# A change to a kernel

A Trainium2 kernel in raw Bass. Each change is traced through the code before it is run; then its result is given, and at the end why.

## The inputs

From the reference program:

~~~python
kernel_name = 'mk_decoder_preln_d2_seqx_r8_137bc7'
~~~

The reference program's inputs, by name, type and shape:

~~~text
x: float32 [2, 256, 128]
ctx_768: float32 [2, 512, 96]
L0_attn_mask: bool [256, 256]
L0_attn_Wq: float32 [128, 128]
L0_attn_Wk: float32 [128, 128]
L0_attn_Wv: float32 [128, 128]
L0_attn_Wout: float32 [128, 128]
L0_xattn_Wq: float32 [128, 512]
L0_xattn_Wk: float32 [96, 512]
L0_xattn_Wv: float32 [96, 512]
L0_xattn_Wout: float32 [512, 128]
L0_xattn_bout: float32 [128]
L0_ffn_g_info: float32 [12, 2, 128]
L0_ffn_W_qkv: float32 [128, 384]
L0_ffn_W_proj: float32 [128, 128]
L0_ffn_b_proj: float32 [128]
L1_attn_Wq: float32 [128, 128]
L1_attn_Wk: float32 [128, 128]
L1_attn_Wv: float32 [128, 128]
L1_attn_Wbeta: float32 [128, 16]
L1_attn_Wg: float32 [128, 128]
L1_attn_Wout: float32 [128, 128]
L1_attn_ln_g: float32 [128]
L1_attn_ln_b: float32 [128]
L1_xattn_Wq: float32 [128, 1024]
L1_xattn_Wk: float32 [96, 1024]
L1_xattn_Wv: float32 [96, 1024]
L1_xattn_Wo: float32 [1024, 128]
L1_xattn_bo: float32 [128]
L1_ffn_W_fc: float32 [512, 128]
L1_ffn_ln_w: float32 [512]
L1_ffn_ln_b: float32 [512]
L1_ffn_W_proj: float32 [128, 512]
~~~

## The kernel

This version passes the check below. Parts that the changes do not touch are left out, as marked.

~~~python
from contextlib import ExitStack
import numpy as np
import concourse.bass as bass
from concourse import mybir
ALU = mybir.AluOpType
ACT = mybir.ActivationFunctionType
AX = mybir.AxisListType.X
F32 = mybir.dt.float32
F16 = mybir.dt.float16
P = 128
B = 2
S = 256
T = B * S
NT = T // P
D = 128
# ... lines 16 to 18 left out
REG = 5
H16 = 16
LN_EPS = 1e-5
LN_EXP = "natural_log_exp_and_others"
BIG = 32768.0
ROWS, MAXROW, POSROW, NEGROW = 99, 96, 97, 98
# ... lines 25 to 31 stand in the diff
    c[:, C_ID:C_ID + P] = np.eye(P)
    c[:, C_NQ] = -1.0 * (p // 32 == 1)
    c[:, C_NK] = -1.0 * (p // 32 == 2)
    half = np.zeros((P, NCH), np.float16)
    for j in range(8):
# ... lines 37 to 43 stand in the diff
AT = {unit: a for a, unit in enumerate(UNITS)}
SCALE = {"A": 8 ** -0.5, "F": 8 ** -0.5, "X": 64 ** -0.5, "Y": 64 ** -0.5}
SMALL = [a for a, (p, b, u) in enumerate(UNITS) if p in "AF"]
WIDE = [a for a, (p, b, u) in enumerate(UNITS) if p in "XY"]
NORM = {"A": 0, "X": 1, "F": 2, "Y": 4}
BANKED = ("cT", "kq", "k", "q", "v", "v8", "max", "turn", "zT", "out", "xT", "cq", "cs", "rs", "rt", "rv", "rz",
# ... lines 50 to 52 left out
class Order:
    def __init__(self):
        self.jobs, self.open, self.ended = [], [], None
    def add(self, *jobs):
        self.jobs += jobs
# ... lines 58 to 79 left out
def plan():
    o = Order()
    def mx(a, first=0, end=4):
        return [("max", a, i) for i in range(first, end)]
    def turn(a):
        return [("turn", a, 0)]
    def prep(a):
        return [("q" if a_wide(a) else "kq", a, 0)]
    def key(a):
        return [("k", a, 0)]
    def values(p, b, first, end):
        each = 1 if p == "X" else 2
        return [("v", (p, b), i) for i in range(first * each, end * each)]
# ... lines 93 to 103 left out
    def norm(n, b):
        return [("ln1", n, b), ("ln2", n, b)]
    def rooted(kind, *at):
# ... lines 107 to 113 stand in the diff
        6: prep(A1 + 1) + mx(A1, 2), 7: turn(A1) + mx(A1 + 1, 0, 2)})
    run("A", 1, {
        1: [("zT", 0, 0)], 2: [("out", 0, 0)] + norm(1, 0)[:1], 3: norm(1, 0)[1:] + [("xT", 1, 0)], 4: [("res", 1, 0)],
# ... lines 117 to 127 left out
    o.add(*values("Y", 0, 1, 2), den, *values("Y", 0, 2, 3)[:1], ("out", 1, 1), *norm(2, 1),
          *values("Y", 0, 2, 3)[1:], ("xT", 2, 1), ("cq", 0, 1), *values("Y", 0, 3, 4), ("cr", 0, 1),
# ... lines 130 to 143 stand in the diff
          *step(0, 5, *key(Y0 + 1)), ("ln2", 3, 1), *step(0, 6, ("xT", 3, 1)), *step(0, 7, *key(Y0 + 2)), ("dp", 1, 0),
          ("do", 0, 0), ("dv1", 0, 0), ("dp", 1, 1), ("dv2", 0, 0), ("dp", 1, 2), ("dy", 0, 0), ("dn", 1, 0), ("dw", 0, 0), *norm(4, 0),
# ... lines 146 to 161 left out
ORDERS = {name: ORDER for name in ("sp", "pool", "pe", "act", "dve")}
BANK = {job: n for n, job in enumerate(job for job in ORDERS["pe"] if job[0] in BANKED)}
# ... lines 164 to 175 left out
def decoder(nc, g, cf, ch, out):
    with ExitStack() as ctx:
        def sb(name, shape, dt=F32):
            return ctx.enter_context(nc.sbuf_tensor(name, shape, dt))
        sems = {}
        def sem(name):
            if name not in sems:
                sems[name] = ctx.enter_context(nc.semaphore(name))
            return sems[name]
        cst = sb("cst", [P, NCF])
        csth = sb("csth", [P, NCH], F16)
        ident = cst[:, C_ID:C_ID + P]
# ... lines 188 to 203 left out
        wx = {p: sb(f"w_{p}", [P, 3, 2, 128 * COUNT[p]], F16) for p in "XY"}
# ... lines 205 to 208 left out
        wo8 = {p: sb(f"wo_{p}", [P, D]) for p in "AF"}
        wo2 = {p: sb(f"wo_{p}", [P, COUNT[p], D]) for p in "XY"}
        wdo = sb("wdo", [P, D])
        bias_out = {p: sb("bias_" + p, [P, D]) for p in "XFY"}
        lng = sb("lng", [P, D])
        lnb = sb("lnb", [P, D])
        qg = sb("qg", [P, D])
# ... lines 216 to 221 left out
        Kr = sb("Kr", [P, B, 4, S], F16)
        Qr = sb("Qr", [P, B, 3, 4, S], F16)
# ... lines 224 to 234 left out
        znT = sb("znT", [P, B, S])
        rd8 = sb("rd8", [P, 2, 2, 4])
# ... lines 237 to 246 stand in the diff
        kqn = sb("kqn", [P, B, 3, 4 * H16])
# ... lines 248 to 253 stand in the diff
            if i < 8:
                return V8[:].rearrange("p t h c -> p (t h c)")[:, i * S:(i + n) * S]
            return Qr[:].bitcast(F32).rearrange("p b u j s -> p (b u j s)")[:, (i - 8) * S:(i - 8 + n) * S]
        early, late = R0[:], zn[:].rearrange("p u t -> p (u t)")
        raw = {}
# ... lines 259 to 275 left out
        simrow = room(0, 15, 2)[0:1, :].rearrange("p (b s) -> p b s", b=B)
        cls_q = room(0, 8, 2).bitcast(F16)[0:1, :].rearrange("p (c b s) -> p c b s", c=2, b=B)
        cls_k = room(0, 10, 2).bitcast(F16)[0:1, :].rearrange("p (c b s) -> p c b s", c=2, b=B)
# ... lines 279 to 284 stand in the diff
        n_var = nth("dve", "ln1", "dv1", "ev1")
        n_norm = nth("act", "ln1", "dv1", "ev1")
# ... lines 287 to 289 left out
        def consumed(engine, *job):
            engine.wait_ge(sem(f"aux_free{BANK[job] % 3}"), BANK[job] // 3 + 1)
        def free(ins, job):
            ins.then_inc(sem(f"aux_free{BANK[job] % 3}"), 1)
        def bank(job):
            return AUX[:, BANK[job] % 3, :]
# ... lines 296 to 307 left out
        def hidden(b, t):
            return R0[:, (8 * b + 2 * t) * S:(8 * b + 2 * t + 2) * S]
# ... lines 310 to 313 left out
        def _(sp):
            def load(dst, src, name):
                sp.dma_start(dst, src).then_inc(sem(name), 16)
            def bcast(v):
                return v.unsqueeze(0).to_broadcast([P, v.shape[0]])
            def rows(a):
                p, b, u = UNITS[a]
                consumed(sp, "turn", a, 0)
                if a_wide(a):
                    sp.dma_start(Q12[64:65, w_at[a] % 3, 2:4, :], mrow[0:2, a % 2, :]).then_inc(sem(f"rows{a % 2}"), 16)
# ... lines 324 to 326 left out
            def place_keys(a):
# ... lines 328 to 330 left out
                for dst, src in ((K1[64:128, r, 0, :], K1[0:64, r, 0, :]), (K1[0:64, r, 1, :], K1[64:128, r, 1, :]),
                                 (K2[0:64, r, 0, :], Kl[0:64, e, :]), (K2[0:64, r, 1, :], Kl[64:128, e, :])):
                    sp.dma_start(dst, src).then_inc(sem(f"placed_k{e}"), 16)
            def place_queries(a):
                i = w_at[a]
                r, e = i % 3, i % 2
                consumed(sp, "q", a, 0)
                sp.dma_start(Q12[0:64, r, 1:4:2, :], Q12[64:128, r, 2, :].unsqueeze(1).to_broadcast([64, 2, S]))\
                    .then_inc(sem(f"placed_q{e}"), 16)
                for h in range(2):
                    sp.dma_start(Q12[64:128, r, h, :], Ql[64 * h:64 * h + 64, e, :]).then_inc(sem(f"placed_q{e}"), 16)
# ... lines 342 to 352 stand in the diff
                load(raw[n], g[n], "wa_in")
            load(x[:, 2:4, :], g["x"][1].rearrange("(t p) d -> p t d", p=P), "x_in1")
            load(ctx_tok, g["ctx"].rearrange("b (t p) d -> p (b t) d", p=P), "ctx_in")
# ... lines 356 to 378 stand in the diff
                    sp.wait_ge(sem("k2_set"), 1)
                if kind == "turn":
                    rows(i)
                elif kind == "k":
# ... lines 383 to 388 stand in the diff
                    consumed(sp, "out", 1, 1)
                    load(wfc.rearrange("p (a d) -> p a d", a=4), g["f_Wfc"].rearrange("(a p) d -> p a d", p=P), "wf_in")
                    load(wpj, g["f_Wpj"], "wf_in")
                    load(lnw1, bcast(g["f_lnw"]), "wf_in")
                    load(lnb1, bcast(g["f_lnb"]), "wf_in")
                elif kind == "eo":
                    consumed(sp, "eo", i, 0)
                    sp.dma_start(out[i].rearrange("(t p) d -> p t d", p=P), x[:, 2 * i:2 * i + 2, :]).then_inc(sem("out_done"), 16)
            sp.wait_ge(sem("out_done"), 32)
        @block.gpsimd
        def _(pool):
            done = {}
            def alone(ins, name):
                done[name] = done.get(name, 0) + 1
                ins.then_inc(sem(name), 1)
                pool.wait_ge(sem(name), done[name])
# ... lines 405 to 408 left out
            for n, at in (("c0_Wv", WV), ("c0_Wk", WK), ("c0_Wq", WQ)):
                nc.gpsimd.tensor_tensor(at["X", 1], raw[n], at["X", 0], ALU.subtract).then_inc(sem("x_split"), 1)
# ... lines 411 to 415 left out
            pool.wait_ge(sem("wm_in"), 16)
# ... lines 417 to 420 left out
            pool.wait_ge(sem("wd_in"), 16 * 5)
# ... lines 422 to 424 left out
            pool.wait_ge(sem("wy_in"), 48)
# ... lines 426 to 440 left out
            for job in ORDERS["pool"]:
# ... lines 442 to 444 left out
                elif kind == "dn":
                    consumed(pool, "dp", i, 2)
                    pool.wait_ge(sem("vec_in"), 16 * 6)
                    by_tok = lambda r: r.rearrange("p (t d) -> p t d", t=2)
# ... lines 449 to 458 stand in the diff
            def three(dst, left, right, start=True, stop=True):
                (lh, ll), (rh, rl) = left, right
# ... lines 461 to 465 left out
            def xT(b, t=None):
# ... lines 467 to 487 left out
            def values(a, k, half):
                p, b, u = UNITS[a]
                c = chunk(a, k)
                pe.wait_ge(sem("exp_done"), n_exp["sc", a, (k, half)])
                if k == 0 and half == 0 and a >= 2:
                    pe.wait_ge(sem("norm_done"), a - 1)
                if not a_wide(a):
                    if half == 0:
                        return
                    if k == 0:
                        consumed(pe, "v8", NORM[p], b)
                    for j in range(4):
                        last = mm(ACC[32 * j:32 * j + 32, a % 2, 0:S], V8[:, 2 * b + k, 4 * u + j, :],
                                  Pr[:, c % 3, j * S:(j + 1) * S], start=(k == 0), stop=(k == 1), tile_position=(0, 32 * j))
                else:
                    if u == 0 and half == 0:
                        for i in range(2 * k, 2 * k + 2):
                            for n in range(COUNT[p] // 4):
                                consumed(pe, "v", (p, b), i * (COUNT[p] // 4) + n)
                    for h in range(2):
                        last = mm(ACC[64 * h:64 * h + 64, a % 2, 0:S],
                                  V[:, b * 4 + 2 * k + half, (2 * u + h) * 64:(2 * u + h + 1) * 64],
                                  Pr[:, c % 3, (2 * half + h) * S:(2 * half + h + 1) * S],
                                  start=(k == 0 and half == 0), stop=(k == 1 and half == 1), tile_position=(0, 64 * h))
                if half == 1:
                    last.then_inc(sem("values_done"), 1)
# ... lines 514 to 525 left out
            def banked(job):
# ... lines 527 to 562 left out
                elif kind == "v":
                    p, b = i
                    t, half = divmod(j, COUNT[p] // 4)
                    consumed(pe, "cT", b, 0)
                    pe.wait_ge(sem("x_split" if p == "X" else "y_split"), 1)
# ... lines 568 to 575 left out
                elif kind == "max":
# ... lines 577 to 579 left out
                    if a_wide(i):
# ... lines 581 to 583 left out
                        r = w_at[i] % 3
                        last = mm(dst, Q12[:, r, e, rows], K1[:, r, e, :], start=True, stop=True)
                    else:
# ... lines 587 to 593 stand in the diff
                        for m in range(2):
                            last = mm(dst[:, m * S:(m + 1) * S], Qr[0:n, b, u % 3, 2 * e + m, rows], Kr[0:n, b, u, :],
                                      start=True, stop=True)
# ... lines 597 to 602 left out
                elif kind == "zT":
                    if i == 2:
                        pe.wait_ge(sem("merged"), j + 1)
                    else:
                        pe.wait_ge(sem("norm_done"), AT["A", j, 3] + 1)
# ... lines 608 to 610 left out
                elif kind == "out":
                    p = "AXF Y"[i]
                    pe.wait_ge(sem("wo_in"), 16 * 5)
                    if p in "AF":
                        consumed(pe, "zT", i, j)
                        for t in range(2):
# ... lines 617 to 625 stand in the diff
                    consumed(pe, "xT", 2, j)
                    pe.wait_ge(sem("f_split"), 1)
                    w = [WR["F", "q", h][:, :, 0, :] for h in range(2)]
                    for t in range(2):
                        last = three(dst[:, t * P:(t + 1) * P].rearrange("p (u c) -> p u c", u=4), xT(j, t), w)
                elif kind == "cs":
                    pe.wait_ge(sem("sim_done"), j + 1)
# ... lines 633 to 658 stand in the diff
                    for u in range(4):
                        last = nc.tensor.transpose(dst[0:REG, u * P:(u + 1) * P], Zreg[:, u, :], ident)
                elif kind == "dp":
                    consumed(pe, "xT", 3, i)
                    pe.wait_ge(sem("d_split"), 5)
                    for m, n in enumerate(("kq", "v", "g")[j]):
                        size = WD[n, 0].shape[1]
                        for t in range(2):
                            at = 2 * m * P + t * size
# ... lines 668 to 683 left out
                    pe.wait_ge(sem("d_sum"), 7 * i + 7)
# ... lines 685 to 719 left out
                last.then_inc(sem("aux_ready"), 1)
# ... lines 721 to 735 left out
        def _(act):
            A = nc.scalar.activation
            def exponentials(a, k, half):
# ... lines 739 to 742 left out
                if c >= 3 and half == 0:
                    act.wait_ge(sem("values_done"), c - 2)
                    before, k0 = divmod(c - 3, 2)
# ... lines 746 to 755 left out
            for job in ORDERS["act"]:
# ... lines 757 to 768 left out
                        A(W8["A", 0][:], raw["a_Wv"], ACT.Identity).then_inc(sem("a_high"), 1)
# ... lines 770 to 772 left out
                            A(at["X", 0], raw[n], ACT.Identity).then_inc(sem("x_high"), 1)
                elif kind == "cT":
                    act.wait_ge(sem("aux_ready"), n + 1)
                    A(ctxh[:, i * SC:(i + 1) * SC], src[0:DC, :], ACT.Identity).then_inc(sem("ctx_high"), 1)
                elif kind == "xT":
                    act.wait_ge(sem("aux_ready"), n + 1)
                    A(xh[:, j, :], src[:, 0:S], ACT.Identity).then_inc(sem("x_turned"), 1)
                elif kind == "kq":
# ... lines 781 to 783 left out
                    act.wait_ge(sem("aux_ready"), n + 1)
                    A(hi[0:MAXROW + 1, e, :, :].rearrange("p m s -> p (m s)"), src[0:MAXROW + 1, :], ACT.Identity).then_inc(sem("high_done"), 1)
                elif kind in ("k", "q"):
# ... lines 787 to 789 left out
                    act.wait_ge(sem("aux_ready"), n + 1)
                    dst = K1[:, w % 3, :, :] if kind == "k" else Q12[:, w % 3, 0:3:2, :]
                    cols = SC if kind == "k" else S
                    A(dst, src[:, 0:cols].unsqueeze(1).to_broadcast([P, 2, cols]), ACT.Identity).then_inc(sem("high_done"), 1)
                elif kind == "v":
                    p, b = i
                    t, half = divmod(j, COUNT[p] // 4)
                    act.wait_ge(sem("aux_ready"), n + 1)
                    free(A(V[:, 4 * b + t, half * 512:(half + 1) * 512], src, ACT.Identity), job)
                elif kind == "v8":
                    act.wait_ge(sem("v8_set"), 1)
                    act.wait_ge(sem("aux_ready"), n + 1)
                    free(A(V8[:, 2 * j:2 * j + 2, :, :].rearrange("p t h c -> p (t h) c")[:, :, 0:8],
                           src[:, 0:S].rearrange("p (a d) -> p a d", d=8), ACT.Identity), job)
                elif kind == "turn":
                    if i >= 2:
                        rows_sent(act, i - 2)
                    act.wait_ge(sem("aux_ready"), n + 1)
                    hu = 2 if a_wide(i) else 4
                    free(A(mrow[0:hu, i % 2, :], src[0:hu, 0:S], ACT.Identity, scale=-1.0), job)
                elif kind == "zc":
                    act.wait_ge(sem("values_done"), 2 * i + 2)
                    if i >= 2:
                        act.wait_ge(sem("norm_done"), i - 1)
                    A(Zs[:, i % 2, 0:S], ACC[:, i % 2, 0:S], ACT.Identity).then_inc(sem("z_copied"), 1)
                elif kind == "den":
                    act.wait_ge(sem("den_ready"), i + 1)
                    if i >= 2:
                        act.wait_ge(sem("norm_done"), i - 1)
                    A(Zs[:, i % 2, 0:S], ACC[:, i % 2, S:2 * S], ACT.Ln).then_inc(sem("den_ln"), 1)
                    act.wait_ge(sem("den_ln"), n_dens[i])
                    A(Zs[:, i % 2, S:2 * S], Zs[:, i % 2, 0:S], ACT.Exp, scale=-1.0).then_inc(sem("den_inverted"), 1)
# ... lines 822 to 825 left out
                elif kind == "zT":
                    act.wait_ge(sem("aux_ready"), n + 1)
# ... lines 828 to 831 left out
                elif kind == "cq":
                    act.wait_ge(sem("aux_ready"), n + 1)
                    A(squares[j], src[:, 0:S], ACT.Square).then_inc(sem("cq_squares"), 1)
                elif kind == "cr":
# ... lines 836 to 843 stand in the diff
                    free(A(room(i, 2, 2), src, ACT.Identity), job)
                elif kind == "dp" and j == 2:
                    act.wait_ge(sem("aux_ready"), n + 1)
                    each = src[:, 0:2 * (D + H16)].rearrange("p (t c) -> p t c", t=2)
                    A(beta[:, i, :].rearrange("p (t h) -> p t h", t=2), each[:, :, D:D + H16], ACT.Exp, scale=-1.0).then_inc(sem("d_ebeta"), 1)
                    gate = room(i, 4).rearrange("p (t d) -> p t d", t=2)
                    A(gate, each[:, :, 0:D], ACT.Exp, scale=-1.0).then_inc(sem("d_egate"), 1)
                    act.wait_ge(sem("d_egate"), 3 * i + 1)
                    A(gate, gate, ACT.Ln, bias=1.0).then_inc(sem("d_egate"), 1)
                    act.wait_ge(sem("d_egate"), 3 * i + 2)
                    A(gate, gate, ACT.Exp, scale=-1.0).then_inc(sem("d_egate"), 1)
# ... lines 855 to 857 left out
                elif kind == "dt":
                    act.wait_ge(sem("aux_ready"), n + 1)
                    if j == 0:
                        A(room(i, 15).bitcast(F16), src, ACT.Identity).then_inc(sem("d_high"), 1)
# ... lines 862 to 870 stand in the diff
                elif kind == "dv1":
                    act.wait_ge(sem("var_done"), n_var[job])
                    t = slice(2 * i, 2 * i + 2)
                    inverse_root(rstd[:, t], rt1[:, t], rt2[:, t], n_roots[job]).then_inc(sem("root_done"), 1)
                elif kind == "dy":
                    act.wait_ge(sem("aux_ready"), n + 1)
                    free(A(room(i, 9), src[:, 0:S], ACT.Identity), job)
# ... lines 878 to 888 stand in the diff
                    inverse_root(rstd[:, t], rt1[:, t], rt2[:, t], n_roots[job]).then_inc(sem("root_done"), 1)
                elif kind == "et":
                    act.wait_ge(sem("aux_ready"), n + 1)
                    A(hidden_half(i, j, 0), src, ACT.Identity).then_inc(sem("h_high"), 1)
        @block.vector
        def _(dve):
            v = nc.vector
            steps = [0]
            def then(ins):
                steps[0] += 1
                ins.then_inc(sem("dve_step"), 1)
                dve.wait_ge(sem("dve_step"), steps[0])
# ... lines 901 to 919 left out
            def norm(a):
                p, b, u = UNITS[a]
                if not a_wide(a):
                    dve.wait_ge(sem("den_ready"), a + 1)
                    z = ACC[:, a % 2, S:2 * S].rearrange("p (t j c) -> p t j c", t=2, j=4)
                    r = rd8[:, a % 2, :, :]
                    then(v.reciprocal(r, z[:, :, :, 8]))
                    v.tensor_tensor(zt[:, 2 * b:2 * b + 2, 4 * u:4 * u + 4, :], z[:, :, :, 0:8],
                                    r.unsqueeze(3).to_broadcast([P, 2, 4, 8]), ALU.mult).then_inc(sem("norm_done"), 1)
                    return
                if a == WIDE[0]:
                    dve.wait_ge(sem("y_split"), 3)
                    dve.wait_ge(sem("d_split"), 5)
                dst, t, r = zn[:, u, tokens(b)], Zs[:, a % 2, 0:S], Zs[:, a % 2, S:2 * S]
                dve.wait_ge(sem("den_inverted"), w_at[a] + 1)
                then(v.tensor_tensor(t, ACC[:, a % 2, S:2 * S], r, ALU.mult))
# ... lines 936 to 956 stand in the diff
            over = lambda r: r.unsqueeze(2).to_broadcast([P, r.shape[1], 8])
            for job in ORDERS["dve"]:
# ... lines 959 to 961 left out
                if kind == "split" and i == 0:
                    for n, w in enumerate("kq"):
                        dve.wait_ge(sem("a_high"), n + 1)
                        v.tensor_tensor(WR["A", w, 1], raw["a_W" + w].rearrange("p (u c) -> p u c", u=4).unsqueeze(2)
                                        .to_broadcast([P, 4, 4, 32]), WR["A", w, 0], ALU.subtract).then_inc(sem("a_split"), 1)
                    dve.wait_ge(sem("a_high"), 3)
                    v.tensor_tensor(W8["A", 1][:], raw["a_Wv"], W8["A", 0][:], ALU.subtract).then_inc(sem("a_split"), 1)
# ... lines 969 to 980 left out
                elif kind == "res":
# ... lines 982 to 985 left out
                    else:
                        dve.wait_ge(sem("vec_in"), 16 * 6)
                        bias = bias_out["AXF Y"[i]]
                        then(v.tensor_tensor(own, own, bias[:].unsqueeze(1).to_broadcast([P, 2, D]), ALU.add))
                elif kind == "xT":
                    dve.wait_ge(sem("x_turned"), n_xn["ln2", i, j])
                    free(v.tensor_tensor(xl[:, j, :], src[:, 0:S], xh[:, j, :], ALU.subtract), job)
                elif kind == "kq":
# ... lines 994 to 996 left out
                    v.scalar_tensor_tensor(qn[0:MAXROW + 1, e, :], hi[0:MAXROW + 1, e, 1, :], cst[0:MAXROW + 1, C_NQ:C_NQ + 1],
                                           src[0:MAXROW + 1, S:2 * S], ALU.mult, ALU.add).then_inc(sem("qn_done"), 1)
# ... lines 999 to 1001 left out
                    dve.wait_ge(sem("qn_done"), n_mask[job])
                    v.tensor_tensor(Qr[0:MAXROW + 1, b, u % 3, :, :],
                                    qn[0:MAXROW + 1, e, :].unsqueeze(1).to_broadcast([MAXROW + 1, 4, S]), blocks,
                                    ALU.mult).then_inc(sem("masked"), 1)
                    if p == "F":
# ... lines 1007 to 1013 stand in the diff
                    if kind == "k":
                        free(v.tensor_tensor(Kl[:, e, :], src, K1[:, w_at[i] % 3, 0, :], ALU.subtract), job)
# ... lines 1016 to 1032 left out
                elif kind == "gq1":
                    dve.wait_ge(sem("vec_in"), 16 * 6)
                    then(v.tensor_tensor(room(0, 14)[:, 0:D], qg[:], qg[:], ALU.mult))
                    v.tensor_reduce(gn[:, 0, :], heads(room(0, 14)[:, 0:D]), AX, ALU.add).then_inc(sem("gq_sums"), 1)
                elif kind == "gq2":
# ... lines 1038 to 1040 left out
                    v.tensor_tensor(heads(qg[:]), heads(qg[:]), over(gn[:, 2, :]), ALU.mult).then_inc(sem("gq_done"), 1)
                elif kind == "cq":
# ... lines 1043 to 1047 left out
                    v.tensor_reduce(n2[:, j, 0, :], heads(squares[j]), AX, ALU.add).then_inc(sem("cq_sums"), 1)
                    consumed(dve, *job)
                    then(v.tensor_reduce(n2[:, j, 3, :], heads(dots), AX, ALU.add))
                elif kind == "cr":
                    dve.wait_ge(sem("cq_root"), j + 1)
                    refine(n2[:, j, 2, :], n2[:, j, 1, :], n2[:, j, 0, :])
                    then(v.tensor_tensor(n2[:, j, 3, :], n2[:, j, 3, :], n2[:, j, 2, :], ALU.mult))
                    v.tensor_reduce(sim[:, 2 * j:2 * j + 2], n2[:, j, 3, :].rearrange("p (t h) -> p t h", t=2), AX, ALU.add)\
# ... lines 1056 to 1073 stand in the diff
                elif kind == "rz":
                    ready(job)
                    z = src[0:REG, :].rearrange("p (a c) -> p a c", c=32)
# ... lines 1077 to 1079 left out
                elif kind == "rm":
                    consumed(dve, "rz", i, 0)
                    dve.wait_ge(sem("norm_done"), AT["F", i, 3] + 1)
                    z = zt[0:REG, 2 * i, :, :]
                    v.scalar_tensor_tensor(z, z, 0.5, zreg[:, i, :, :], ALU.mult, ALU.add).then_inc(sem("merged"), 1)
# ... lines 1085 to 1093 left out
                    free(v.tensor_tensor(heads(room(i, 9)), heads(bank(("dp", i, 1))[:, 0:S]), over(beta[:, i, :]), ALU.mult), ("dp", i, 1))
# ... lines 1095 to 1098 left out
                elif kind == "dn":
# ... lines 1100 to 1102 left out
                    v.tensor_tensor(heads(room(i, 2, 2)), heads(room(i, 2, 2)), over(kqn[:, i, 2, :]), ALU.mult).then_inc(sem("d_token"), 1)
# ... lines 1104 to 1106 left out
                elif kind == "dt" and j == 0:
                    dve.wait_ge(sem("d_high"), i + 1)
                    free(v.tensor_tensor(room(i, 16).bitcast(F16), src, room(i, 15).bitcast(F16), ALU.subtract), job)
                elif kind == "dj":
                    if j == 0:
                        consumed(dve, "dt", i, 1)
                    ready(job)
                    at = room(i, 12, 2) if j % 2 == 0 else room(i, 8, 2)
# ... lines 1115 to 1127 stand in the diff
                elif kind == "dv2":
                    deviation(i, n_norm["dv1", i, 0])
# ... lines 1130 to 1144 left out
                elif kind == "tg2":
                    dve.wait_ge(sem("wf_in"), 64)
                    for n, w in enumerate((wfc, wpj)):
                        v.tensor_reduce(gam[:, n:n + 1], w, AX, ALU.add, apply_absolute_value=True).then_inc(sem("abs_sums"), 1)
# ... lines 1149 to 1205 left out
~~~

## The check

Each version is built for the chip and then run in the instruction-level simulator with its race detector on. The run must end, and the outputs must be finite and agree with the reference within bounds. A version can fail by a data race, a semaphore race, a deadlock, NaN or inf, wrong values, a read of memory that it has not written, or a refusal by the build. The simulator fills memory that was never written with NaN and refuses most reads of bytes that still belong to an earlier tile. The race detector takes semaphore waits and drains, with what follows from them, as order. Queue order serves between TensorE's matmuls and transposes, except in the row-tile case below; on another engine it does not order a compute instruction's write after an earlier compute instruction's read, whatever the distance. It also counts as data races, when nothing orders them, two engines on one PSUM bank and 32-partition quadrant, reads included; two matmuls from different row tiles of one tiling mode into one bank and quadrant; and two Pool instructions in which different Q7 cores both read or both write the same 16 partitions, the cores being counted from each operand's start partition. A wait on an engine's compute instruction covers its earlier compute instructions. Most reads of SBUF or PSUM bytes last written under another tensor's name are refused, padding included.

## Change 1, to the kernel above

~~~diff
--- before.py
+++ after.py
@@ -25,7 +25,8 @@
 C_ID, C_NQ, C_NK = 0, 128, 129
 NCF = 130
 R_SEL, R_BLK, R_QX = 0, 8 * P, 8 * P + 4 * S
-NCH = R_QX + 16 * REG
+NQX = 8
+NCH = R_QX + 16 * NQX
 def constants():
     c = np.zeros((P, NCF), np.float32)
     p = np.arange(P)
@@ -37,7 +38,7 @@
         half[:, R_SEL + j * P:R_SEL + (j + 1) * P] = p[:, None] == (p[None, :] // 8) * 8 + j
     for j in range(4):
         half[0:96, R_BLK + j * S:R_BLK + (j + 1) * S] = ((p[0:96] % 32) // 8 == j)[:, None]
-    half[NEGROW, R_QX:R_QX + 16 * REG] = 1.0
+    half[NEGROW, R_QX:R_QX + 16 * NQX] = 1.0
     return c, half
 COUNT = {"A": 4, "X": 4, "F": 4, "Y": 8}
 UNITS = [(p, b, u) for p in "AXFY" for b in range(B) for u in range(COUNT[p])]
@@ -107,7 +108,7 @@
         return [(kind + "1", *at), (kind + "2", *at)]
     A1, X0, X1, F0, F1, Y0, Y1 = (AT[p, b, 0] for p, b in (("A", 1), ("X", 0), ("X", 1), ("F", 0), ("F", 1), ("Y", 0), ("Y", 1)))
     o.add(("ln1", 0, 0), ("split", 0, 0), ("ln2", 0, 0), ("cT", 0, 0), ("xT", 0, 0), *prep(0), ("v8", 0, 0), ("cT", 1, 0))
-    o.add(*prep(1), *mx(0), ("ln1", 0, 1), *turn(0), ("split", 1, 0), ("ln2", 0, 1), *mx(1, 0, 2), ("xT", 0, 1))
+    o.add(*prep(1), *mx(0), ("ln1", 0, 1), *turn(0), ("split", 1, 0), ("ln2", 0, 1), *mx(1, 0, 2), ("xT", 0, 1), *[("ld", 0, n) for n in range(5)])
     o.add(*values("X", 0, 0, 1), ("v8", 0, 1), ("res", 0, 0), ("res", 0, 1), *values("X", 0, 1, 3))
     run("A", 0, {
         1: values("X", 0, 3, 4), 3: key(X0), 4: prep(A1), 5: key(X0 + 1) + mx(A1, 0, 2),
@@ -130,14 +131,14 @@
           *values("Y", 1, 0, 1), ("cs", 0, 1), ("cl", 0, 0), ("v8", 2, 1), ("res", 2, 1), *values("Y", 1, 1, 2), *mx(F0),
           *turn(F0), *values("Y", 1, 2, 3), *mx(F0 + 1, 0, 2))
     run("F", 0, {
-        0: [("rs", 0, 0)], 1: [("rs", 0, 1)], 2: [("rs", 0, 2)], 3: [("rs", 0, 3)] + values("Y", 1, 3, 4), 4: prep(F1) + [("rt", 0, 0)],
+        3: [("rs", 0, 0)] + values("Y", 1, 3, 4), 4: prep(F1) + [("rt", 0, 0)],
         5: [("rv", 0, 0)] + mx(F1, 0, 2), 6: prep(F1 + 1) + mx(F1, 2) + [("rz", 0, 0)], 7: turn(F1) + mx(F1 + 1, 0, 2)})
     def step(b, j, *others):
         return [("dj", b, j), *others, ("ds", b, j)]
     run("F", 1, {
-        0: [("rs", 1, 0)], 1: [("rm", 0, 0), ("zT", 2, 0)], 2: [("out", 2, 0), ("rs", 1, 1)] + norm(3, 0)[:1],
-        3: norm(3, 0)[1:] + [("rs", 1, 2), ("xT", 3, 0)],
-        4: [("dp", 0, 0), ("rs", 1, 3)], 5: [("dp", 0, 1), ("dp", 0, 2), ("dn", 0, 0), ("rt", 1, 0)],
+        1: [("rm", 0, 0), ("zT", 2, 0)], 2: [("out", 2, 0)] + norm(3, 0)[:1],
+        3: norm(3, 0)[1:] + [("xT", 3, 0)],
+        4: [("dp", 0, 0), ("rs", 1, 0)], 5: [("dp", 0, 1), ("dp", 0, 2), ("dn", 0, 0), ("rt", 1, 0)],
         6: [("dt", 0, 0), ("dt", 0, 1), ("rv", 1, 0)], 7: [("rz", 1, 0)]}, {6: [], 7: step(0, 0)})
     zt = o.flush()
     o.add(*step(0, 1), zt, ("rm", 1, 0), *step(0, 2, *key(Y0)), *step(0, 3, ("zT", 2, 1)), *step(0, 4, ("out", 2, 1)), ("ln1", 3, 1),
@@ -237,10 +238,10 @@
         sim = sb("sim", [P, NT])
         n2 = sb("n2", [P, B, 4, 2 * H16])
         ext = sb("ext", [1, 8])
-        Qx = sb("Qx", [P, B, 4, 4, REG], F16)
-        mreg = sb("mreg", [4 * REG, 2, 4])
-        Preg = sb("Preg", [4 * REG, 4, S])
-        PregT = sb("PregT", [P, 8, 4 * REG])
+        Qx = sb("Qx", [P, B, 4, 4, NQX], F16)
+        mreg = sb("mreg", [P, 2])
+        Preg = sb("Preg", [P, B, S])
+        PregT = sb("PregT", [P, B, 2, P])
         Zreg = sb("Zreg", [P, 4, REG])
         rreg = sb("rreg", [REG, 16])
         zreg = sb("zreg", [REG, B, 16, 8])
@@ -248,6 +249,7 @@
         beta = sb("beta", [P, B, 2 * H16])
         gam = sb("gam", [P, 8])
         R0 = sb("R0", [P, 17 * S])
+        Qs = sb("Qs", [P, 2, S])
         def room(b, i, n=1):
             if b == 0:
                 return R0[:, i * S:(i + n) * S]
@@ -279,6 +281,7 @@
         SC3 = ctx.enter_context(nc.psum_tensor("SC3", [P, 3, 512], F32))
         AUX = ctx.enter_context(nc.psum_tensor("AUX", [P, 3, 512], F32))
         ACC = ctx.enter_context(nc.psum_tensor("ACC", [P, 2, 512], F32))
+        CLASS_DMAS = 4
         n_exp = nth("act", "sc")
         n_mask = nth("dve", "kq")
         n_high = nth("act", "kq", "k", "q")
@@ -342,11 +345,8 @@
             def class_rows():
                 sp.wait_ge(sem("cls_done"), 1)
                 for c, row in ((0, POSROW), (1, NEGROW)):
-                    for b in range(B):
-                        sp.dma_start(Kr[row:row + 1, b, :, :], cls_k[:, c, b, :].unsqueeze(1).to_broadcast([1, 4, S]))\
-                            .then_inc(sem("class_rows"), 16)
-                        sp.dma_start(Qr[row:row + 1, b, :, :, :].rearrange("p u j s -> p (u j) s"),
-                                     cls_q[:, c, b, :].unsqueeze(1).to_broadcast([1, 12, S])).then_inc(sem("class_rows"), 16)
+                    for dst, src, n in ((Kr[row, :, :, :], cls_k, 4), (Qr[row].rearrange("b u j s -> b (u j) s"), cls_q, 12)):
+                        sp.dma_start(dst, src[0, c, :, :].unsqueeze(1).to_broadcast([B, n, S])).then_inc(sem("class_rows"), 16)
             load(x[:, 0:2, :], g["x"][0].rearrange("(t p) d -> p t d", p=P), "x_in0")
             load(cst[:], cf, "cst_in")
             for n in ("a_Wk", "a_Wq", "a_Wv"):
@@ -356,23 +356,29 @@
             load(csth[:], ch, "csth_in")
             for n in ("c0_Wv", "c0_Wk", "c0_Wq"):
                 load(raw[n], g[n], "wx_in")
-            load(raw["m_Wqkv"], g["m_Wqkv"], "wm_in")
-            for n in ("d_Wk", "d_Wq", "d_Wv", "d_Wg", "d_Wbeta"):
-                load(raw[n], g[n], "wd_in")
-            for n in ("c1_Wv", "c1_Wk", "c1_Wq"):
-                load(raw[n], g[n], "wy_in")
-            load(wo8["A"][:], g["a_Wo"], "wo_in")
-            load(wo8["F"][:], g["m_Wo"], "wo_in")
-            load(wo2["X"][:], g["c0_Wo"].rearrange("(u p) n -> p u n", p=P), "wo_in")
-            load(wo2["Y"][:], g["c1_Wo"].rearrange("(u p) n -> p u n", p=P), "wo_in")
-            load(wdo[:], g["d_Wo"], "wo_in")
-            for p, n in (("X", "c0_bo"), ("F", "m_bo"), ("Y", "c1_bo")):
-                load(bias_out[p][:], bcast(g[n]), "vec_in")
-            load(qg[:], bcast(g["m_g"][0, 0, :]), "vec_in")
-            load(lng[:], bcast(g["d_lng"]), "vec_in")
-            load(lnb[:], bcast(g["d_lnb"]), "vec_in")
-            for b in range(B):
-                load(Qx[:, b].rearrange("p u j r -> p (u j r)"), ch[:, R_QX:R_QX + 16 * REG], "qx_in")
+            def later(group):
+                if group == 0:
+                    load(raw["m_Wqkv"], g["m_Wqkv"], "wm_in")
+                elif group == 1:
+                    for n in ("d_Wk", "d_Wq", "d_Wv", "d_Wg", "d_Wbeta"):
+                        load(raw[n], g[n], "wd_in")
+                elif group == 2:
+                    for n in ("c1_Wv", "c1_Wk", "c1_Wq"):
+                        load(raw[n], g[n], "wy_in")
+                elif group == 3:
+                    load(wo8["A"][:], g["a_Wo"], "wo_in")
+                    load(wo8["F"][:], g["m_Wo"], "wo_in")
+                    load(wo2["X"][:], g["c0_Wo"].rearrange("(u p) n -> p u n", p=P), "wo_in")
+                    load(wo2["Y"][:], g["c1_Wo"].rearrange("(u p) n -> p u n", p=P), "wo_in")
+                    load(wdo[:], g["d_Wo"], "wo_in")
+                else:
+                    for p, n in (("X", "c0_bo"), ("F", "m_bo"), ("Y", "c1_bo")):
+                        load(bias_out[p][:], bcast(g[n]), "vec_in")
+                    load(qg[:], bcast(g["m_g"][0, 0, :]), "vec_in")
+                    load(lng[:], bcast(g["d_lng"]), "vec_in")
+                    load(lnb[:], bcast(g["d_lnb"]), "vec_in")
+                    for b in range(B):
+                        load(Qx[:, b].rearrange("p u j r -> p (u j r)"), ch[:, R_QX:R_QX + 16 * NQX], "qx_in")
             for job in ORDERS["sp"]:
                 kind, i, j = job
                 if (kind, i) == ("k", WIDE[0]):
@@ -383,6 +389,8 @@
                     place_keys(i)
                 elif kind == "q":
                     place_queries(i)
+                elif kind == "ld":
+                    later(j)
                 elif kind == "cl":
                     class_rows()
                 elif job == ("tg1", 0, 0):
@@ -449,10 +457,12 @@
                     for n, w in enumerate((lng, lnb)):
                         nc.gpsimd.tensor_tensor(by_tok(room(i, 5 + n)), by_tok(room(i, 4)),
                                                 w[:].unsqueeze(1).to_broadcast([P, 2, D]), ALU.mult).then_inc(sem("gates_set"), 1)
-                elif kind == "ds" and j >= 1:
-                    consumed(pool, "dj", i, j)
-                    before = room(i, 2) if j == 1 else room(i, 7)
-                    alone(nc.gpsimd.tensor_tensor(room(i, 7), before, room(i, 2 + j % 2), ALU.add), "d_sum")
+                elif kind == "ds":
+                    pool.wait_ge(sem("d_state"), 8 * i + j + 1)
+                    pool.wait_ge(sem("d_queries"), 8 * i + j + 1)
+                    alone(nc.gpsimd.tensor_tensor(room(i, 2 if j else 7), room(i, j % 2), Qs[:, j % 2, :], ALU.mult), "d_term")
+                    if j:
+                        alone(nc.gpsimd.tensor_tensor(room(i, 7), room(i, 7), room(i, 2), ALU.add), "d_sum")
         @block.tensor
         def _(pe):
             mm = nc.tensor.matmul
@@ -587,7 +597,7 @@
                         if j == 0:
                             pe.wait_ge(sem("masked"), n_mask["kq", i, 0])
                             if p == "F":
-                                pe.wait_ge(sem("class_rows"), 16 * 8)
+                                pe.wait_ge(sem("class_rows"), 16 * CLASS_DMAS)
                             else:
                                 pe.wait_ge(sem("kr_set"), 1)
                         n = MAXROW + 1 if p == "A" else ROWS
@@ -617,9 +627,10 @@
                             last = mm(dst[:, t * P:(t + 1) * P], znT[:, j, t * P:(t + 1) * P], wo8[p][:], start=True, stop=True)
                     else:
                         n = COUNT[p]
-                        pe.wait_ge(sem("norm_done"), AT[p, j, n - 1] + 1)
-                        for t in range(2):
-                            for u in range(n):
+                        for u in range(n):
+                            if u >= n - 2:
+                                pe.wait_ge(sem("norm_done"), AT[p, j, u] + 1)
+                            for t in range(2):
                                 last = mm(dst[:, t * P:(t + 1) * P], zn[:, u, j * S + t * P:j * S + (t + 1) * P], wo2[p][:, u, :],
                                           start=(u == 0), stop=(u == n - 1))
                 elif kind == "cq":
@@ -633,26 +644,22 @@
                     for t in range(2):
                         last = nc.tensor.transpose(dst[0:1, t * P:(t + 1) * P], sim[:, 2 * j + t:2 * j + t + 1], ident)
                 elif kind == "rs":
-                    a = AT["F", i, j]
-                    if j == 0:
-                        pe.wait_ge(sem("class_rows"), 16 * 8)
-                    pe.wait_ge(sem("qx_done"), n_mask["kq", a, 0] - len(SMALL) // 2)
-                    last = mm(dst[0:4 * REG, 0:S], Qx[0:ROWS, i, j, :, :].rearrange("p j r -> p (j r)"), Kr[0:ROWS, i, j, :],
-                              start=True, stop=True)
+                    pe.wait_ge(sem("class_rows"), 16 * CLASS_DMAS)
+                    pe.wait_ge(sem("qx_done"), n_mask["kq", AT["F", i, 3], 0] - len(SMALL) // 2)
+                    for u in range(4):
+                        last = mm(dst[32 * u:32 * u + 32, 0:S], Qx[0:ROWS, i, u, :, :].rearrange("p j r -> p (j r)"),
+                                  Kr[0:ROWS, i, u, :], start=True, stop=True, tile_position=(0, 32 * u))
                 elif kind == "rt":
-                    for u in range(4):
-                        consumed(pe, "rs", i, u)
-                    for u in range(4):
-                        for k in range(2):
-                            c = (2 * u + k) * 4 * REG
-                            last = nc.tensor.transpose(dst[:, c:c + 4 * REG], Preg[:, u, k * P:(k + 1) * P], ident[0:4 * REG, 0:4 * REG])
+                    consumed(pe, "rs", i, 0)
+                    for k in range(2):
+                        last = nc.tensor.transpose(dst[:, k * P:(k + 1) * P], Preg[:, i, k * P:(k + 1) * P], ident)
                 elif kind == "rv":
                     consumed(pe, "rt", i, 0)
                     for u in range(4):
                         for k in range(2):
                             for m in range(4):
                                 last = mm(dst[32 * m:32 * m + 32, u * REG:(u + 1) * REG], V8[:, 2 * i + k, 4 * u + m, :],
-                                          PregT[:, 2 * u + k, m * REG:(m + 1) * REG], start=(k == 0), stop=(k == 1),
+                                          PregT[:, i, k, 32 * u + NQX * m:32 * u + NQX * m + REG], start=(k == 0), stop=(k == 1),
                                           tile_position=(0, 32 * m))
                 elif kind == "rz":
                     consumed(pe, "rv", i, 0)
@@ -836,8 +843,8 @@
                     act.wait_ge(sem("cq_sums"), j + 1)
                     inverse_root(n2[:, j, 2, :], n2[:, j, 1, :], n2[:, j, 0, :], n_roots[job]).then_inc(sem("cq_root"), 1)
                 elif kind == "rs":
-                    act.wait_ge(sem("reg_max"), 4 * i + j + 1)
-                    free(A(Preg[:, j, :], src[0:4 * REG, 0:S], ACT.Exp, scale=SCALE["F"], bias=mreg[:, i, j:j + 1]), job)
+                    act.wait_ge(sem("reg_max"), i + 1)
+                    free(A(Preg[:, i, :], src[:, 0:S], ACT.Exp, scale=SCALE["F"], bias=mreg[:, i:i + 1]), job)
                 elif kind == "dp" and j == 0:
                     act.wait_ge(sem("aux_ready"), n + 1)
                     A(room(i, 0, 2), src, ACT.Square).then_inc(sem("d_squares"), 1)
@@ -862,9 +869,15 @@
                     else:
                         free(A(room(i, 10, 2), src, ACT.Identity), job)
                 elif kind == "dj":
+                    n = BANK[job]
+                    if 8 * i + j >= 2:
+                        act.wait_ge(sem("d_term"), 8 * i + j - 1)
+                    act.wait_ge(sem("aux_ready"), n + 1)
+                    A(Qs[:, j % 2, :], src[:, S:2 * S], ACT.Identity).then_inc(sem("d_queries"), 1)
                     act.wait_ge(sem("d_kk"), 8 * i + j + 1)
+                    act.wait_ge(sem("d_queries"), 8 * i + j + 1)
                     kk = room(i, 12 if j % 2 == 0 else 8)
-                    A(kk, kk, ACT.Identity, bias=1.0).then_inc(sem("d_decay"), 1)
+                    free(A(kk, kk, ACT.Identity, bias=1.0), job)
                 elif kind == "do":
                     act.wait_ge(sem("aux_ready"), n + 1)
                     free(A(room(i, 14), src[:, 0:S], ACT.Identity), job)
@@ -878,11 +891,12 @@
                 elif kind == "tt":
                     act.wait_ge(sem("aux_ready"), n + 1)
                     free(A(pjT if i else fcT, src, ACT.Identity), job)
-                elif kind == "eh":
-                    act.wait_ge(sem("aux_ready"), n + 1)
-                    free(A(hidden(i, j), src, ACT.Gelu), job)
-                    if j == 1:
-                        nc.scalar.preload_act_table_set(LN_EXP)
+                elif kind == "eh" and j == 1:
+                    for t in range(2):
+                        one = ("eh", i, t)
+                        act.wait_ge(sem("aux_ready"), BANK[one] + 1)
+                        free(A(hidden(i, t), bank(one), ACT.Gelu), one)
+                    nc.scalar.preload_act_table_set(LN_EXP)
                 elif kind == "ev1":
                     act.wait_ge(sem("var_done"), n_var[job])
                     t = slice(2 * i, 2 * i + 2)
@@ -936,21 +950,14 @@
                 then(v.tensor_tensor(dst, ACC[:, a % 2, 0:S], r, ALU.mult))
                 v.scalar_tensor_tensor(dst, t, 2.0, dst, ALU.subtract, ALU.mult).then_inc(sem("norm_done"), 1)
             def classes():
-                for n, op in enumerate((ALU.min, ALU.max)):
-                    last = v.tensor_reduce(ext[:, n:n + 1], simrow[:, :, REG:S], mybir.AxisListType.XY, op)
-                then(last)
-                then(v.tensor_tensor(ext[:, 2:3], ext[:, 1:2], ext[:, 0:1], ALU.subtract))
-                then(v.reciprocal(ext[:, 3:4], ext[:, 2:3]))
-                then(v.tensor_scalar(simrow, simrow, ext[:, 0:1], ext[:, 3:4], ALU.subtract, ALU.mult))
-                pos = cls_q[:, 0, :, :]
-                then(v.tensor_scalar(pos, simrow, 0.9, None, ALU.is_gt))
-                v.tensor_scalar(cls_q[:, 1, :, :], pos, -1.0, 1.0, ALU.mult, ALU.add)
-                v.tensor_scalar(cls_k[:, 0, :, :], pos, BIG, -BIG, ALU.mult, ALU.add)
-                then(v.tensor_scalar(cls_k[:, 1, :, :], pos, -BIG, None, ALU.mult))
-                v.memset(cls_q[:, 0, :, 0:REG], 1.0)
-                v.memset(cls_q[:, 1, :, 0:REG], 0.0)
-                then(v.memset(cls_k[:, 0, :, 0:REG], 0.0))
-                v.memset(cls_k[:, 1, :, 0:REG], 0.0).then_inc(sem("cls_done"), 1)
+                then(v.tensor_tensor(ext[:, 4:5], ext[:, 0:1], ext[:, 2:3], ALU.min))
+                then(v.tensor_tensor(ext[:, 5:6], ext[:, 1:2], ext[:, 3:4], ALU.max))
+                then(v.tensor_scalar(ext[:, 6:7], ext[:, 5:6], ext[:, 4:5], 0.9, ALU.subtract, ALU.mult))
+                pos = cls_q[:, 0, :, REG:S]
+                then(v.tensor_scalar(pos, simrow[:, :, REG:S], ext[:, 4:5], ext[:, 6:7], ALU.subtract, ALU.is_gt))
+                v.tensor_scalar(cls_k[:, 0, :, REG:S], pos, BIG, -BIG, ALU.mult, ALU.add)
+                v.tensor_scalar(cls_k[:, 1, :, REG:S], pos, -BIG, None, ALU.mult)
+                v.tensor_scalar(cls_q[:, 1, :, REG:S], pos, -1.0, 1.0, ALU.mult, ALU.add).then_inc(sem("cls_done"), 1)
             def ready(job):
                 dve.wait_ge(sem("aux_ready"), BANK[job] + 1)
             heads = lambda r: r.rearrange("p (a d) -> p a d", d=8)
@@ -1007,7 +1014,7 @@
                         if (b, u) == (0, 0):
                             dve.wait_ge(sem("qx_in"), 32)
                         dve.wait_ge(sem("masked"), n_mask[job])
-                        v.tensor_copy(Qx[0:MAXROW, b, u, :, :], Qr[0:MAXROW, b, u % 3, :, 0:REG]).then_inc(sem("qx_done"), 1)
+                        v.tensor_copy(Qx[0:MAXROW, b, u, :, :], Qr[0:MAXROW, b, u % 3, :, 0:NQX]).then_inc(sem("qx_done"), 1)
                 elif kind in ("k", "q"):
                     e = w_at[i] % 2
                     dve.wait_ge(sem("high_done"), n_high[job])
@@ -1056,18 +1063,26 @@
                         .then_inc(sem("sim_done"), 1)
                 elif kind == "cs":
                     ready(job)
-                    free(v.tensor_copy(simrow[:, j, :], src[0:1, 0:S]), job)
+                    if j == 0:
+                        v.memset(cls_q[:, 0, :, 0:REG], 1.0)
+                        v.memset(cls_q[:, 1, :, 0:REG], 0.0)
+                        v.memset(cls_k[:, 0, :, 0:REG], 0.0)
+                        v.memset(cls_k[:, 1, :, 0:REG], 0.0)
+                    v.tensor_copy(simrow[:, j, :], src[0:1, 0:S]).then_inc(sem("row_copied"), 1)
+                    v.tensor_reduce(ext[:, 2 * j:2 * j + 1], src[0:1, REG:S], AX, ALU.min).then_inc(sem("row_copied"), 1)
+                    free(v.tensor_reduce(ext[:, 2 * j + 1:2 * j + 2], src[0:1, REG:S], AX, ALU.max), job)
                 elif kind == "cl":
+                    dve.wait_ge(sem("row_copied"), 2 * B)
                     for b in range(B):
                         consumed(dve, "cs", 0, b)
                     classes()
                 elif kind == "rs":
                     ready(job)
-                    then(v.tensor_reduce(mreg[:, i, j:j + 1], src[0:4 * REG, 0:S], AX, ALU.max))
-                    v.tensor_scalar(mreg[:, i, j:j + 1], mreg[:, i, j:j + 1], -SCALE["F"], None, ALU.mult).then_inc(sem("reg_max"), 1)
+                    then(v.tensor_reduce(mreg[:, i:i + 1], src[:, 0:S], AX, ALU.max))
+                    v.tensor_scalar(mreg[:, i:i + 1], mreg[:, i:i + 1], -SCALE["F"], None, ALU.mult).then_inc(sem("reg_max"), 1)
                 elif kind == "rt":
                     ready(job)
-                    free(v.tensor_copy(PregT[:].rearrange("p a b -> p (a b)"), src[:, 0:8 * 4 * REG]), job)
+                    free(v.tensor_copy(PregT[:, i, :, :].rearrange("p a b -> p (a b)"), src[:, 0:2 * P]), job)
                 elif kind == "rv":
                     ready(job)
                     free(v.tensor_copy(Zreg[:].rearrange("p a b -> p (a b)"), src[:, 0:4 * REG]), job)
@@ -1115,13 +1130,11 @@
                     v.tensor_tensor(at.rearrange("p (m s) -> p m s", m=2), src[:, 0:S].unsqueeze(1).to_broadcast([P, 2, S]),
                                     room(i, 10, 2).rearrange("p (m s) -> p m s", m=2), ALU.mult).then_inc(sem("d_kk"), 1)
                 elif kind == "ds":
-                    dve.wait_ge(sem("d_decay"), 8 * i + j + 1)
+                    consumed(dve, "dj", i, j)
+                    if j >= 2:
+                        dve.wait_ge(sem("d_term"), 8 * i + j - 1)
                     at = room(i, 12, 2) if j % 2 == 0 else room(i, 8, 2)
-                    state = room(i, j % 2)
-                    then(v.tensor_tensor_scan(state, at[:, 0:S], at[:, S:2 * S], 0.0, ALU.mult, ALU.add))
-                    if j >= 2:
-                        dve.wait_ge(sem("d_sum"), 7 * i + max(1, j - 2))
-                    free(v.tensor_tensor(room(i, 2 + j % 2), state, bank(("dj", i, j))[:, S:2 * S], ALU.mult), ("dj", i, j))
+                    v.tensor_tensor_scan(room(i, j % 2), at[:, 0:S], at[:, S:2 * S], 0.0, ALU.mult, ALU.add).then_inc(sem("d_state"), 1)
                 elif kind == "dv1":
                     consumed(dve, "do", i, 0)
                     variance(i, lambda t: room(i, 14)[:, (t - 2 * i) * P:(t - 2 * i + 1) * P])
~~~

### Trace

1. The diff, in its order.
- `NQX = 8`: `csth` grows by 48 fp16 columns; `Qx` columns per head go from 5 to 8.
- Plan: five `("ld", 0, n)` jobs; the register scores `rs` become one job per batch.
- Buffers: `Qx`, `mreg`, `Preg`, `PregT` are reshaped; `Qs` [P, 2, S] is new.
- SP: `class_rows` issues 4 DMAs instead of 8; later weight loads move behind `ld`.
- Pool: `ds` multiplies (`d_term`), then adds (`d_sum`).
- PE: `rs`, `rt`, `rv` in the new layout; `out` waits per unit.
- ACT: `rs`; `dj` gains a PSUM copy into `Qs` (`d_queries`) and the bank release; both `eh` run at j == 1.
- DVE: `classes`, `cs`, `cl`, `rs`, `rt` change; `ds` is only the scan (`d_state`).

2. Does the register layout agree? `Qx[:, b]` holds 4·4·8 = 128 columns, and 16·NQX = 128 are loaded. Unit u gives 4·8 = 32 output columns, so `rs` fills partitions 0–31, 32–63, 64–95 and 96–127. The DVE copy writes rows 0:96; rows 96–98 come from the constant, with NEGROW = 1. Everything read by the 99-row matmul has a writer. `rv` takes columns 32u+8m to 32u+8m+5: for u = 3, m = 3 that is 120:125, inside 128.

3. Can the four `rs` matmuls clash in one bank? Each has `start=True` at its own quadrant and column tile `(0, 32 * u)`, with the same row tile. The Trainium skill's PSUM page says clearing is per bank and quadrant, so no unit clears another. DVE then reduces, `reg_max` reaches i+1, and ACT reads after it: `act.wait_ge(sem("reg_max"), i + 1)`. That pair is ordered on the shared bank.

4. `rs` waits for the last F unit of its batch, u = 3. `qx_done` is counted over F copies in DVE order, and a wait covers earlier DVE work, so units 0 to 2 are covered. F, batch 0 starts `rs` in slot 3; batch 1 in slot 4. The exact position of unit 3's `kq` lies in left-out lines of `run`.

5. Class rows. Semaphore total: 2 classes · 2 tensors = 4 DMAs, and `16 * CLASS_DMAS` = 64. The destination `Kr[row, :, :, :]` is [2, 4, 256] and the source broadcasts to [2, 4, 256]; for `Qr`, [2, 12, 256] on both sides. An integer index on the partition axis removes that axis if the access pattern is built literally, and DMA rules take the partition from dim 0. The printed lines do not show how the builder represents it; this remains an uncertainty.

6. Class arithmetic. `cs` puts min and max in ext 0, 1 for j = 0 and ext 2, 3 for j = 1. `row_copied` gets two increments per job, 4 in total, equal to `2 * B`; the final reduction of each job is covered by `consumed(dve, "cs", 0, b)`. Then ext 4 = min, ext 5 = max, ext 6 = 0.9·(max−min), and `(sim − min) > ext6` is the old test multiplied by a positive range. The four memsets cover 0:REG and the computed parts REG:S, so `cls_done` follows writes of all columns. Earlier users of rooms 8 to 11 are in left-out lines.

7. Moved loads. SP reaches `ld` in its order before class rows, key placements and the tail; the engines that need `wm_in`, `wd_in`, `wy_in`, `wo_in`, `vec_in` and `qx_in` still wait for unchanged totals. SP jobs ahead of `ld` are row sends for `turn(0)`, which depend on A's first weights and `csth`, still loaded up front. No circular wait appears there. The per-unit `out` waits run over `n - 2` and `n - 1`; unit n−2's `norm_done` covers the earlier units.

8. Delta recurrence counts, i = 0. For j = 0: scan gives `d_state` = 1, ACT gives `d_queries` = 1, Pool writes room 7 and `d_term` = 1. For j = 2: ACT and DVE both wait for `d_term` ≥ 1, so `Qs[:, 0]` and room 0 are free of Pool's term 0. For j = 7: both need 6, which is term 5. `d_sum` gets 7 increments per batch, matching `7 * i + 7`. For i = 1, j = 0 both wait for 7 on the ACT/DVE formula only where it applies: ACT tests `8 * i + j >= 2` and waits for 7; DVE has no such wait, but it writes batch 1's rooms. Counts close.

9. Who touches the `dj` bank at the same time? At i = 0, j = 0, PE raises `aux_ready` to `BANK[job] + 1`. DVE does `ready(job)` and reads `src[:, 0:S]` in the `tensor_tensor` that signals `d_kk`. ACT does `act.wait_ge(sem("aux_ready"), n + 1)` and reads `src[:, S:2 * S]` into `Qs`. Both columns lie in the same 2 KiB bank, `AUX[:, BANK[job] % 3, :]`, in all four quadrants.

10. Does any line order those two reads? ACT's wait for `d_kk` ≥ 8i+j+1 stands after the `Qs` copy, ahead of only the bias activation. DVE's `dj` waits for `dt` at j = 0 and for `aux_ready`; it never waits for `d_queries`. ACT's `d_term` wait at j ≥ 2 concerns term j−2, whose producers precede this step's `d_kk`. `consumed(dve, "dj", i, j)` in `ds` comes after the DVE read. Nothing orders the pair in either direction, at any of the 16 steps. Before the change only DVE read this bank, so the conflict is new. The Trainium skill's PSUM page treats ScalarE and VectorE reads of one bank and quadrant as a collision even with disjoint columns.

11. Remaining: the new Pool operands are all SBUF, legal for it, and `alone` separates consecutive Pool work. `eh` holds its first bank until j == 1; with three banks this is safe if fewer than three banked jobs intervene, and that order is left out. `Qs` adds 2 KiB and `PregT` about 1.4 KiB per partition; no total can be formed from the printed lines.

12. Weighing: the class-row access pattern is a possible but unshown fault. The two unordered reads of the `dj` bank follow entirely from printed lines and hold on every schedule, since the detector judges order rather than luck in timing. The forecast is a data race, a PSUM bank conflict between ACT's `Qs` copy and DVE's `d_kk` multiply, first at `("dj", 0, 0)`.

Verdict before the run: it fails with a data race (chance of passing: 6 in 100).

### Result

The version was refused by the build.

~~~text
ValueError: I-191: neuron-cc cannot compile the DMA traced at kernel.py:349. Its source access pattern on R0 is [[256, 2], [0, 4], [1, 256]] ([step, count] in elements, after Bass reshaped it to match the other side), starting at element 5120. Dim 0 has a step of 256, but dim 0 on SB visits partitions, which are 8704 elements apart in this tensor. To stay inside one partition, make that partition dim 0 with a count of 1 and put the steps in later dims, for example tile[p : p + 1, :].rearrange("o (a b) -> o a b", b=...). To visit several partitions, step a multiple of 8704 elements, or issue one DMA for each step of dim 0.
  line 1217, in kernel: r = _run(nc, [arrays], core_ids=[0])
~~~

## Trying a fix

Step 5 left this open. The message names the source on `R0`: `cls_k[0, c, :, :]` drops the partition axis, so the batch step of 256 becomes dim 0. Element 5120 is room 10 in fp16, 10·256·2, and 8704 is 17·256·2. `cls_q[0, ...]`, `Kr[row, ...]` and `Qr[row]` slip alike. The repair must keep a one-partition dim 0. One DMA per batch, which the message offers, does so with three-dim patterns that the build accepted before, and needs a count of 8. Two faults stand behind it: step 10's unordered `dj` reads, cured by waiting for `d_kk` before the `Qs` copy; and `out` with `t` innermost, where the second `start=True` clears the first group's bits in the shared bank, so unit 1 overwrites unit 0's sum.

~~~diff
--- before.py
+++ after.py
@@ -282,5 +282,5 @@
         AUX = ctx.enter_context(nc.psum_tensor("AUX", [P, 3, 512], F32))
         ACC = ctx.enter_context(nc.psum_tensor("ACC", [P, 2, 512], F32))
-        CLASS_DMAS = 4
+        CLASS_DMAS = 8
         n_exp = nth("act", "sc")
         n_mask = nth("dve", "kq")
@@ -346,6 +346,8 @@
                 sp.wait_ge(sem("cls_done"), 1)
                 for c, row in ((0, POSROW), (1, NEGROW)):
-                    for dst, src, n in ((Kr[row, :, :, :], cls_k, 4), (Qr[row].rearrange("b u j s -> b (u j) s"), cls_q, 12)):
-                        sp.dma_start(dst, src[0, c, :, :].unsqueeze(1).to_broadcast([B, n, S])).then_inc(sem("class_rows"), 16)
+                    for b in range(B):
+                        for dst, src, n in ((Kr[row:row + 1, b, :, :], cls_k, 4),
+                                            (Qr[row:row + 1, b, :, :, :].rearrange("p u j s -> p (u j) s"), cls_q, 12)):
+                            sp.dma_start(dst, src[:, c, b, :].unsqueeze(1).to_broadcast([1, n, S])).then_inc(sem("class_rows"), 16)
             load(x[:, 0:2, :], g["x"][0].rearrange("(t p) d -> p t d", p=P), "x_in0")
             load(cst[:], cf, "cst_in")
@@ -628,8 +630,8 @@
                     else:
                         n = COUNT[p]
-                        for u in range(n):
-                            if u >= n - 2:
-                                pe.wait_ge(sem("norm_done"), AT[p, j, u] + 1)
-                            for t in range(2):
+                        for t in range(2):
+                            for u in range(n):
+                                if t == 0 and u >= n - 2:
+                                    pe.wait_ge(sem("norm_done"), AT[p, j, u] + 1)
                                 last = mm(dst[:, t * P:(t + 1) * P], zn[:, u, j * S + t * P:j * S + (t + 1) * P], wo2[p][:, u, :],
                                           start=(u == 0), stop=(u == n - 1))
@@ -874,6 +876,6 @@
                         act.wait_ge(sem("d_term"), 8 * i + j - 1)
                     act.wait_ge(sem("aux_ready"), n + 1)
+                    act.wait_ge(sem("d_kk"), 8 * i + j + 1)
                     A(Qs[:, j % 2, :], src[:, S:2 * S], ACT.Identity).then_inc(sem("d_queries"), 1)
-                    act.wait_ge(sem("d_kk"), 8 * i + j + 1)
                     act.wait_ge(sem("d_queries"), 8 * i + j + 1)
                     kk = room(i, 12 if j % 2 == 0 else 8)
~~~

Every class-row pattern now starts with one partition, and 2·2·2 DMAs give the 128 that PE awaits. DVE's `dj` multiply never waits for `d_queries`, so the moved `d_kk` wait closes no circle and orders the bank reads. In `out`, each group closes before the next starts. No space is added. What may still fail rests on left-out lines: the job order around the `eh` and `ld` jobs, and earlier users of the class rooms and room 7. Chance of passing: 70 in 100.

The patched version passed the check.

The pass confirms that the four hunks together satisfy the build and the detector; none was tested alone, and the patched version was not run on a chip. The patch cures the fault for the check. It gives up the halving of the class-row DMAs, the overlap of ACT's `Qs` copy with DVE's bank read, and, in `out`, the t = 1 products of early units ahead of the last `norm_done` wait. In the first try's cause, "overwrites unit 0's sum" holds for t = 0 only.

## Why change 1 failed

The deciding rule is the one the Trainium skill's DMA page gives: an SBUF access pattern takes its partition from dim 0 alone. Before the change, the slices `row:row + 1`, the kept first axis of `cls_k[:, c, b, :]` and the `for b in range(B)` loop left a partition dim of count 1 in front.

Two more rules apply to code that the build never let run. ACT and DVE may not read one bank and quadrant of PSUM at once, even in different columns, and a matmul that starts a group clears the written bits of its whole bank and quadrants. Before the change only DVE read the `dj` bank, and `out` finished one `t` before it started the next.

On a chip. The build refuses this version, so no program exists and nothing reaches a chip.

The trace in hindsight. Step 5 had the place. It noted that an integer index "removes that axis if the access pattern is built literally", then left this as an uncertainty, and step 12 weighed it as unshown. Writing the pattern out from the printed `room(0, 10, 2)` and `R0` would have settled it, and the old code's `row:row + 1` slices pointed the same way.

Steps 9 and 10 found a separate conflict in the `dj` bank. The failing version never ran, so no run shows it; the patched version has the `d_kk` wait ahead of the `Qs` copy.

Step 7 looked only at waits and missed the exchanged loops in `out`. With `t` innermost, `start=(u == 0)` at t = 1 clears the bits of t = 0, which no run tested. The patched version puts `t` outermost again. Step 8 first says that both engines wait for 7 at i = 1, j = 0, and then rightly that DVE has no such wait.

To carry over. When a change merges several on-chip row DMAs into one, write out both access patterns as [step, count] and check that dim 0 is still the partition axis; an integer index there hands dim 0 to a free dimension. When matmul loops sharing a PSUM bank are exchanged, recheck which `start` clears it.
